# A change to a kernel

A Trainium2 kernel in raw Bass. Each change is traced through the code before it is run; then its result is given, and at the end why.

## The inputs

The reference program's inputs, by name, type and shape:

~~~text
x: float32 [4, 512, 256]
ctx_1024: float32 [4, 1601, 256]
mask_S2_ik0: int32 [1601]
L0_xattn_qkv_w: float32 [768, 256]
L0_xattn_proj_w: float32 [256, 256]
L0_xattn_proj_b: float32 [256]
L0_ffn_ln1_g: float32 [256]
L0_ffn_ln1_b: float32 [256]
L0_ffn_w_qkv: float32 [256, 768]
L0_ffn_b_qkv: float32 [768]
L0_ffn_w_o: float32 [256, 256]
L0_ffn_b_o: float32 [256]
L0_ffn_ln2_g: float32 [256]
L0_ffn_ln2_b: float32 [256]
L0_ffn_gate_w: float32 [256, 8]
L0_ffn_gate_b: float32 [8]
L0_ffn_W1: float32 [8, 256, 1024]
L0_ffn_b1: float32 [8, 1024]
L0_ffn_W2: float32 [8, 1024, 256]
L0_ffn_b2: float32 [8, 256]
~~~

## The kernel

This version passes the check below. Parts that the changes do not touch are left out, as marked.

~~~python
from contextlib import ExitStack
import numpy as np
import concourse.bass as bass
from concourse import mybir
P = 128
F32 = mybir.dt.float32
F32R = mybir.dt.float32r
I32 = mybir.dt.int32
U32 = mybir.dt.uint32
ALU = mybir.AluOpType
ACT = mybir.ActivationFunctionType
AX = mybir.AxisListType.X
PASSES = ((1, 0), (0, 1), (0, 0))
def xattn_moe_kernel(nc, x, ctx_in, mask, qkv_w, proj_w, proj_b, ln1_g, ln1_b, w_qkv, b_qkv, w_o, b_o,
                     ln2_g, ln2_b, gate_w, gate_b, W1, b1, W2, b2, out):
    B, S, D = x.shape
    M = ctx_in.shape[1]
    E, _, DFF = W1.shape
    DC = D // P
    NT = S // P
# ... lines 21 to 26 left out
    FT = DFF // P
    NB = B * NT
# ... lines 29 to 37 left out
    with ExitStack() as keep:
        def sb(name, shape, dt=F32, stack=keep):
            return stack.enter_context(nc.sbuf_tensor(name, shape, dt))
        PS = keep.enter_context(nc.psum_tensor("banks", [P, 8, 512], F32))
        def bank(i):
            return PS[:, i, :]
        ident = sb("ident", [P, P])
# ... lines 45 to 50 left out
        Wg_s = sb("gate_s", [P, 2, DC, E], F32R)
        b2_sb = sb("b2_sb", [E, D])
# ... lines 53 to 55 left out
        gb_row = sb("gate_b_row", [P, E])
        iota_e = sb("iota_e", [P, E])
        cols = sb("cols", [P, 4, DC])
# ... lines 59 to 67 stand in the diff
            nc.all_engine_barrier()
        def semaphores(stack, names):
            made = {n: stack.enter_context(nc.semaphore(n)) for n in names.split()}
            return made, list(made.values())
        def chain(eng, sem):
            count = [0]
            def step(ins):
                count[0] += 1
                ins.then_inc(sem, 1)
                eng.wait_ge(sem, count[0])
            return step
        def product(pe, out_ap, lhsT, rhs, k_chunks, first=True, last=True):
            n = 0
            for k in range(k_chunks):
                for a, b in PASSES:
                    ins = pe.matmul(out_ap, lhsT(a, k), rhs(b, k), start=first and n == 0,
                                    stop=last and n == 3 * k_chunks - 1)
                    n += 1
            return ins
        with ExitStack() as st:
            wq_raw = sb("wq_raw", [P, 3 * DC, D], stack=st)
            pj_raw = sb("pj_raw", [P, DC, D], stack=st)
            wqkv_raw = sb("wqkv_raw", [P, DC, 3 * D], stack=st)
            wo_raw = sb("wo_raw", [P, DC, D], stack=st)
            wg_raw = sb("wg_raw", [P, DC, E], stack=st)
# ... lines 93 to 99 stand in the diff
                    loads = [
                        (wq_raw[:, :, :], qkv_w.rearrange("(c p) d -> p c d", p=P)),
                        (pj_raw[:, :, :], proj_w.rearrange("(c p) d -> p c d", p=P)),
                        (b1_rows[:, :], b1.rearrange("e (f p) -> (e f) p", p=P)),
                        (wqkv_raw[:, :, :], w_qkv.rearrange("(c p) n -> p c n", p=P)),
                        (wo_raw[:, :, :], w_o.rearrange("(c p) n -> p c n", p=P)),
                        (wg_raw[:, :, :], gate_w.rearrange("(c p) e -> p c e", p=P)),
# ... lines 107 to 112 stand in the diff
                    vectors = [
                        (b2_sb[:, :], b2),
                        (pb_row[:, :], bcast_rows(proj_b, D)),
                        (bo_row[:, :], bcast_rows(b_o, D)),
                        (bv_row[:, :], bcast_rows(b_qkv[2 * D:3 * D], D)),
                        (gb_row[:, :], bcast_rows(gate_b, E)),
# ... lines 119 to 121 left out
                    ] + [(cols[:, n, :], v.rearrange("(c p) -> p c", p=P))
                         for n, v in enumerate((ln1_g, ln1_b, ln2_g, ln2_b))]
                    for dst, src in vectors:
                        act.dma_start(dst, src, allow_slow_non_contiguous=True).then_inc(s["v_loaded"], 16)
                    for n, dst in enumerate([M_s] * DC + [WvT_s] * DC + [PT_s] * DC):
                        act.wait_ge(s["w_psum"], n + 1)
                        act.activation(dst[:, 0, n % DC, :], PS[:, n, 0:D], ACT.Copy).then_inc(s["w_hi"], 1)
                    act.wait_ge(s["w_psum"], 3 * DC + 1)
                    act.activation(b1_col[:, :], PS[:, 6, 0:E * FT], ACT.Copy)
                    act.wait_ge(s["v_loaded"], 16 * len(vectors))
# ... lines 132 to 143 stand in the diff
                @block.tensor
                def _(pe):
                    pe.wait_ge(s["ident_ready"], 1)
                    pe.wait_ge(s["w_loaded"], 96)
                    for c in range(DC):
                        for k in range(DC):
                            ins = pe.matmul(PS[:, c, 0:D], wq_raw[:, k, c * P:(c + 1) * P], wq_raw[:, DC + k, :],
                                            start=k == 0, stop=k == DC - 1)
                        ins.then_inc(s["w_psum"], 1)
                    for raw, base, b0 in ((wq_raw, 2 * DC, DC), (pj_raw, 0, 2 * DC)):
                        for c in range(DC):
                            for k in range(DC):
                                ins = pe.transpose(PS[:, b0 + c, k * P:(k + 1) * P],
                                                   raw[:, base + k, c * P:(c + 1) * P], ident[:, :])
                            ins.then_inc(s["w_psum"], 1)
                    pe.transpose(PS[:, 6, 0:E * FT], b1_rows[:, :], ident[0:E * FT, 0:E * FT]).then_inc(s["w_psum"], 1)
# ... lines 160 to 165 stand in the diff
                                          ALU.subtract)
                    for n, (dst, src) in enumerate(((Wqkv_s, wqkv_raw), (Wo_s, wo_raw), (Wg_s, wg_raw))):
                        dve.wait_ge(s["raw_hi"], n + 1)
                        dve.tensor_tensor(dst[:, 1], src[:, :, :], dst[:, 0].bitcast(F32), ALU.subtract)
                    dve.wait_ge(s["v_loaded"], 16 * 12)
                    for p, c0, c1 in ((P, 0, MT - 1), (ML, MT - 1, MT)):
                        own(dve.tensor_copy(mask_f[0:p, c0:c1], mask_i[0:p, c0:c1]))
                        dve.tensor_scalar(mask01[0:p, c0:c1], mask_f[0:p, c0:c1], 0.0, None, ALU.not_equal)
            clear(every)
        with ExitStack() as bs:
# ... lines 176 to 180 left out
            def layer_norm(dve, own, src, dst, stats_ready, rstd_ready, n):
# ... lines 182 to 185 left out
                dve.tensor_scalar(veps[:, :], mv[:, :, 1], EPS, None, ALU.add).then_inc(stats_ready, 1)
                dve.wait_ge(rstd_ready, n)
                for t in range(NT):
                    ins = dve.tensor_scalar(dst[:, t, :], src[:, t, :], mv[:, t, 0:1], rstd[:, t:t + 1],
# ... lines 190 to 194 left out
            with nc.Fori(0, B) as b:
                with ExitStack() as st:
# ... lines 197 to 212 left out
                    s, every = semaphores(st, "xq_in ctx_in xr_in stats inv xn_ready own cT_ps cT_hi cT_lo cm_hi cm_lo "
# ... lines 214 to 218 left out
                    with nc.Block() as block:
                        @block.sync
                        def _(sp):
                            sp.dma_start(xq[:, :, :], xb.rearrange("(t p) d -> p t d", p=P)).then_inc(s["xq_in"], 16)
                            sp.dma_start(cn[:, 0:MT - 1, :], cb[0:(MT - 1) * P, :].rearrange("(t p) d -> p t d", p=P))\
                                .then_inc(s["ctx_in"], 16)
                            sp.dma_start(cn[0:ML, MT - 1, :], cb[(MT - 1) * P:M, :]).then_inc(s["ctx_in"], 16)
                            sp.dma_start(xr[:, :, :].rearrange("p (c r) d -> p c r d", r=2),
                                         xb.rearrange("(c p r) d -> p c r d", p=P, r=2)).then_inc(s["xr_in"], 16)
                            sp.wait_ge(s["xr_in"], 16)
                        @block.gpsimd
                        def _(pool):
                            inverse_root(pool, s["stats"], s["inv"], 1)
                            pool.wait_ge(s["ctx_in"], 32)
                            for t in range(MT):
                                m = mrows(t)
                                pool.tensor_scalar(cm[0:m, 0, t, :], cn[0:m, t, :], mask01[0:m, t:t + 1], None,
                                                   ALU.mult).then_inc(s["cm_hi"], 1)
                            pool.wait_ge(s["xr_in"], 16)
                            for t in range(NT):
                                pool.tensor_tensor(xr[:, t, :], xr[:, t, :], pb_row[:, :], ALU.add).then_inc(s["xr_ready"], 1)
# ... lines 240 to 355 left out
                        def _(dve):
# ... lines 357 to 408 left out
                            for r in range(2):
                                for c in range(DC):
                                    dve.wait_ge(s["y_ps"], 2 * r + c + 1)
# ... lines 412 to 414 left out
                with ExitStack() as st:
                    h0 = sb("h0", [P, NT, D], stack=st)
                    hn = sb("h_norm", [P, NT, D], stack=st)
                    h32 = sb("h_t32", [P, DC, S], stack=st)
                    hT = sb("h_ts", [P, 2, DC, S], F32R, stack=st)
# ... lines 420 to 431 left out
                    x2 = late[:, 1, 2:4, :].rearrange("p a (b d) -> p (a b) d", d=D)
# ... lines 433 to 435 left out
                    ti = sb("top_index", [P, NT, 8], U32, stack=st)
                    tf = sb("top_index_f", [P, NT, 8], stack=st)
# ... lines 438 to 440 left out
                    w1c = sb("top_w1", [P, NT], stack=st)
                    w2c = sb("top_w2", [P, NT], stack=st)
                    wa = sb("w_first", [P, NT, E], stack=st)
                    wb = sb("w_second", [P, NT, E], stack=st)
                    wT = sb("w_t", [E, S], stack=st)
# ... lines 446 to 452 stand in the diff
                        return i // NT, i % NT
                    def t_unit(j):
                        return j // (4 * NT), (j // 4) % NT, j % 4
                    with nc.Block() as block:
                        @block.sync
                        def _(sp):
                            sp.wait_ge(s["ones_ready"], 1)
                            sp.wait_ge(s["qk_lo"], 2 * DC)
                            heads = P // DK
                            for hh in range(heads):
                                row = 64 * (hh % 2)
                                at = hh // 2
                                for base, dst, copies in ((0, Qs, (0, 1, 0)), (DC, Ks, (0, 0, 1))):
                                    for n, part in enumerate(copies):
                                        sp.dma_start(
                                            dst[row + n * DK:row + (n + 1) * DK, at:at + heads // 2 * (DC - 1) + 1:heads // 2, :]
                                            .bitcast(F32),
                                            qk[hh * DK:(hh + 1) * DK, part, base:base + DC, :].bitcast(F32)).then_inc(s["stacked"], 16)
                            for g in range(HG):
                                sp.wait_ge(s["m_lo"], g + 1)
                                for h in range(4):
                                    row = 64 * (h % 2) + 3 * DK
# ... lines 475 to 484 stand in the diff
                            inverse_root(pool, s["stats"], s["inv"], 1)
                            pool.memset(va[:, :, :, DK:32], 1.0)
                            inverse_root(pool, s["stats"], s["inv"], 2)
                            pool.wait_ge(s["h0_ready"], 1)
                            for t in range(NT):
                                pool.tensor_tensor(h0[:, t, :], h0[:, t, :], bo_row[:, :], ALU.add).then_inc(s["h0b"], 1)
                            inverse_root(pool, s["stats"], s["inv"], 3)
                        @block.tensor
                        def _(pe):
                            def turn(src, b0, done):
                                for c in range(DC):
                                    for t in range(NT):
                                        ins = pe.transpose(PS[:, b0 + c, t * P:(t + 1) * P],
                                                           src[:, t, c * P:(c + 1) * P], ident[:, :])
                                    ins.then_inc(done, 1)
                            pe.wait_ge(s["hn_ready"], 1)
                            turn(hn, 0, s["hT_ps"])
                            pe.wait_ge(s["hT_lo"], DC)
                            for n in range(2 * DC):
                                product(pe, bank(2 + n), lambda a, k: Wqkv_s[:, a, k, n * P:(n + 1) * P],
                                        lambda a, k: hT[:, a, k, :], DC).then_inc(s["qk_ps"], 1)
# ... lines 506 to 510 left out
                            def pv(u):
# ... lines 512 to 515 left out
                                for h in range(4):
                                    ins = pe.matmul(PS[32 * h:32 * h + 32, 6, :], va[:, kt, 4 * g + h, :],
                                                    pb[:, u % pe_ring, h, :], start=kt == 0, stop=kt == NT - 1)
                                ins.then_inc(s["pv_done"], 1)
                            for i in range(UNITS + LAG + 8):
# ... lines 521 to 527 left out
                                if i % 16 == 2 and 1 <= i // 16 <= HG:
# ... lines 529 to 532 left out
                                    for qt in range(NT):
                                        ins = pe.transpose(PS[0:4, 7, qt * P:(qt + 1) * P], mx[:, qt, 4 * g:4 * g + 4],
# ... lines 535 to 618 left out
                        def _(dve):
# ... lines 620 to 646 left out
                            for i in range(UNITS):
                                h, qt = s_unit(i)
                                dve.wait_ge(s["s_ps"], i + 1)
                                dve.tensor_reduce(mx[:, qt, h:h + 1], bank(i % 3), AX, ALU.max).then_inc(s["s_max"], 1)
# ... lines 651 to 664 left out
                            dve.wait_ge(s["h0b"], NT)
# ... lines 666 to 669 left out
                            dve.engine_nop().then_inc(s["h2_ready"], 1)
# ... lines 671 to 679 left out
                            own(dve.tensor_copy(tf[:, :, :], ti[:, :, :]))
                            dve.tensor_tensor(dd[:, :], top[:, :, 1], top[:, :, 0], ALU.subtract).then_inc(s["d_ready"], 1)
                            dve.wait_ge(s["e_ready"], 1)
                            own(dve.tensor_scalar(sm[:, :], e2[:, :], 1.0, None, ALU.add))
                            own(dve.reciprocal(w1c[:, :], sm[:, :]))
                            own(dve.tensor_tensor(w2c[:, :], e2[:, :], w1c[:, :], ALU.mult))
                            for t in range(NT):
                                own(dve.tensor_scalar(wa[:, t, :], iota_e[:, :], tf[:, t, 0:1], w1c[:, t:t + 1],
                                                      ALU.is_equal, ALU.mult))
# ... lines 689 to 822 stand in the diff
def kernel(**inputs):
    import numpy as _np
# ... lines 825 to 837 left out
~~~

## The check

Each version is built for the chip and then run in the instruction-level simulator with its race detector on. The run must end, and the outputs must be finite and agree with the reference within bounds. A version can fail by a data race, a semaphore race, a deadlock, NaN or inf, wrong values, a read of memory that it has not written, or a refusal by the build. The simulator fills memory that was never written with NaN and refuses most reads of bytes that still belong to an earlier tile.

## Change 1, to the kernel above

~~~diff
--- before.py
+++ after.py
@@ -59,9 +59,20 @@
         bqk_col = sb("bqk_col", [P, 2 * DC])
         mask01 = sb("mask01", [P, MT])
         b1_col = sb("b1_col", [P, E * FT])
-        acc = sb("acc", [P, NB, D])
-        ew = sb("expert_weight", [P, NB, E])
-        hT_s = sb("h_t", [P, 2, DC, B * S], F32R)
+        tri = sb("before", [P, P])
+        ones = sb("ones", [P, P])
+        pick = sb("pick", [P, 2, NB, E])
+        gate = sb("gate", [P, 2, NB])
+        h_rows = nc.dram_tensor("h_rows", (NB * P, D), F32).ap()
+        base_rows = nc.dram_tensor("base_rows", (NB * P, D), F32).ap()
+        BT = 2 * P
+        BODY = 8
+        NBLK = -(-(2 * NB * P // BT + E - 1) // BODY) * BODY
+        sorted_in = nc.dram_tensor("sorted_in", ((NBLK + 1) * BT, D), F32).ap()
+        sorted_out = nc.dram_tensor("sorted_out", (NBLK * BT, D), F32).ap()
+        zeroed = keep.enter_context(nc.semaphore("zeroed"))
+        ZR = (NBLK + 1) * BT // P
+        ZC = ZR // 5
         def clear(sems):
             for s in sems:
                 nc.sync.sem_clear(s)
@@ -93,7 +104,8 @@
             mask_i = sb("mask_i", [P, MT], I32, stack=st)
             mask_f = sb("mask_f", [P, MT], stack=st)
             b1_rows = sb("b1_rows", [E * FT, P], stack=st)
-            s, every = semaphores(st, "w_loaded ident_zero ident_ready w_psum w_hi w_lo raw_hi v_loaded own")
+            zeros = sb("zeros", [P, ZC, D], stack=st)
+            s, every = semaphores(st, "w_loaded ident_zero ident_ready w_psum w_hi w_lo raw_hi v_loaded own zero_ready tri_one")
             with nc.Block() as block:
                 @block.sync
                 def _(sp):
@@ -107,6 +119,11 @@
                     ]
                     for dst, src in loads:
                         sp.dma_start(dst, src).then_inc(s["w_loaded"], 16)
+                    sp.wait_ge(s["zero_ready"], 1)
+                    zv = sorted_in.rearrange("(p r) d -> p r d", p=P)
+                    for z in range(0, ZR, ZC):
+                        sp.dma_start(zv[:, z:z + ZC, :], zeros[:, :, :]).then_inc(zeroed, 16)
+                    sp.wait_ge(zeroed, 16 * 5)
                     sp.wait_ge(s["w_loaded"], 16 * len(loads))
                 @block.scalar
                 def _(act):
@@ -132,12 +149,16 @@
                 @block.gpsimd
                 def _(pool):
                     pool.memset(ident[:, :], 0.0).then_inc(s["ident_zero"], 1)
+                    pool.memset(ones[:, :], 1.0).then_inc(s["tri_one"], 1)
                     pool.memset(halves[:, :], -0.5)
                     for e in range(E):
                         pool.memset(iota_e[:, e:e + 1], float(e))
                     pool.wait_ge(s["ident_zero"], 1)
                     pool.affine_select(out=ident[:, :], in_=ident[:, :], compare_op=ALU.not_equal, fill=1.0,
                                        base=0, pattern=[[-1, P]], channel_multiplier=1).then_inc(s["ident_ready"], 1)
+                    pool.wait_ge(s["tri_one"], 1)
+                    pool.affine_select(out=tri[:, :], in_=ones[:, :], compare_op=ALU.is_gt, fill=0.0,
+                                       base=0, pattern=[[1, P]], channel_multiplier=-1)
                     pool.wait_ge(s["w_loaded"], 96)
                     for dst, src in ((Wqkv_s, wqkv_raw), (Wo_s, wo_raw), (Wg_s, wg_raw)):
                         pool.tensor_copy(dst[:, 0], src[:, :, :]).then_inc(s["raw_hi"], 1)
@@ -160,6 +181,7 @@
                 @block.vector
                 def _(dve):
                     own = chain(dve, s["own"])
+                    dve.memset(zeros[:, :, :], 0.0).then_inc(s["zero_ready"], 1)
                     for n, dst in enumerate([M_s] * DC + [WvT_s] * DC + [PT_s] * DC):
                         dve.wait_ge(s["w_hi"], n + 1)
                         dve.tensor_tensor(dst[:, 1, n % DC, :], PS[:, n, 0:D], dst[:, 0, n % DC, :].bitcast(F32),
@@ -446,7 +468,7 @@
                     s, every = semaphores(st, "stats inv hn_ready own hT_ps h32_ready hT_hi hT_lo qk_ps qk_hi qk_lo v_ps v_ready "
                                               "ones_ready stacked s_ps s_max m_ps m_hi m_lo m_rows st_ps p_ready pv_done o_ps "
                                               "oT_ready on_ps on_ready oS_ps oS_hi oS_lo x2_ps x2_ready h2_ready h2T_ps lg_ps "
-                                              "d_ready e_ready w_ready wT_ps wT_ready bias_ps h0_ready h0b stored hT_kept")
+                                              "d_ready e_ready w_ready wT_ps wT_ready bias_ps h0_ready h0b stored base_ready")
                     LAG = 24
                     UNITS = H * NT
                     def s_unit(i):
@@ -475,10 +497,13 @@
                                     sp.dma_start(Qs[row:row + 2, (4 * g + h) // 2, :].bitcast(F32),
                                                  m2[h:h + 1, g, :, :].bitcast(F32))\
                                         .then_inc(s["m_rows"], 16)
-                            sp.wait_ge(s["hT_lo"], 2 * DC)
-                            sp.dma_start(hT_s[:, :, :, bass.ds(b * S, S)].rearrange("p a c n -> p (a c) n").bitcast(F32),
-                                         hT[:, :, :, :].rearrange("p a c n -> p (a c) n").bitcast(F32)).then_inc(s["hT_kept"], 16)
-                            sp.wait_ge(s["hT_kept"], 16)
+                            sp.wait_ge(s["h2_ready"], 1)
+                            sp.dma_start(h_rows[bass.ds(b * S, S), :].rearrange("(t p) d -> p t d", p=P), hn[:, :, :])\
+                                .then_inc(s["stored"], 16)
+                            sp.wait_ge(s["base_ready"], NT)
+                            sp.dma_start(base_rows[bass.ds(b * S, S), :].rearrange("(t p) d -> p t d", p=P), x2[:, :, :])\
+                                .then_inc(s["stored"], 16)
+                            sp.wait_ge(s["stored"], 32)
                         @block.gpsimd
                         def _(pool):
                             pool.memset(Ks[:, :, :].bitcast(F32), 1.0).then_inc(s["ones_ready"], 1)
@@ -689,134 +714,314 @@
                                 own(dve.tensor_scalar(wb[:, t, :], iota_e[:, :], tf[:, t, 1:2], w2c[:, t:t + 1],
                                                       ALU.is_equal, ALU.mult))
                             own(dve.tensor_tensor(wa[:, :, :], wa[:, :, :], wb[:, :, :], ALU.add))
-                            dve.tensor_copy(ew[:, bass.ds(b * NT, NT), :], wa[:, :, :]).then_inc(s["w_ready"], 1)
+                            dve.engine_nop().then_inc(s["w_ready"], 1)
+                            for k, w in enumerate((w1c, w2c)):
+                                dve.tensor_copy(gate[:, k, bass.ds(b * NT, NT)], w[:, :])
+                                for t in range(NT):
+                                    own(dve.tensor_scalar(wb[:, t, :], iota_e[:, :], tf[:, t, k:k + 1], None, ALU.is_equal))
+                                own(dve.tensor_copy(pick[:, k, bass.ds(b * NT, NT), :], wb[:, :, :]))
                             for t in range(NT):
                                 dve.wait_ge(s["bias_ps"], t + 1)
-                                dve.tensor_tensor(acc[:, bass.ds(b * NT + t, 1), :].rearrange("p a d -> p (a d)"),
-                                                  PS[:, t, 0:D], x2[:, t, :], ALU.add)
+                                dve.tensor_tensor(x2[:, t, :], PS[:, t, 0:D], x2[:, t, :], ALU.add)\
+                                    .then_inc(s["base_ready"], 1)
                     clear(every)
-        with ExitStack() as st:
-            w1r = sb("w1_raw", [P, DC, DFF], stack=st)
-            w2r = sb("w2_raw", [P, FT, D], stack=st)
-            w1s = sb("w1_s", [P, 2, 2, DC, DFF], F32R, stack=st)
-            w2s = sb("w2_s", [P, 2, 2, FT, D], F32R, stack=st)
-            RING = 3
-            hid = sb("hid", [P, RING, 512], stack=st)
-            hs = sb("hid_s", [P, RING, 2, 512], F32R, stack=st)
-            ewc = sb("ew_now", [P, NB, 2], stack=st)
-            b1c = sb("b1_now", [P, 2 * FT], stack=st)
-            s, every = semaphores(st, "w_in w_split own cols_ready hid_ps hid_ready hid_hi hid_lo used y_ps y_read stored w_hi")
-            TB = B * S // 512
-            UNITS = 2 * TB * FT
-            def load(sp, e):
-                sp.dma_start(w1r[:, :, :], W1[e].rearrange("a (c p) f -> p (a c) f", p=P)).then_inc(s["w_in"], 16)
-                sp.dma_start(w2r[:, :, :], W2[e].rearrange("a (c p) d -> p (a c) d", p=P)).then_inc(s["w_in"], 16)
-            def split(pool, buf, n):
-                pool.wait_ge(s["w_in"], 32 * n)
-                pool.tensor_copy(w1s[:, buf, 0], w1r[:, :, :]).then_inc(s["w_hi"], 1)
-                pool.tensor_copy(w2s[:, buf, 0], w2r[:, :, :]).then_inc(s["w_hi"], 1)
-                pool.wait_ge(s["w_hi"], 2 * n)
-                pool.tensor_tensor(w1s[:, buf, 1], w1r[:, :, :], w1s[:, buf, 0].bitcast(F32), ALU.subtract)\
-                    .then_inc(s["w_split"], 1)
-                pool.tensor_tensor(w2s[:, buf, 1], w2r[:, :, :], w2s[:, buf, 0].bitcast(F32), ALU.subtract)\
-                    .then_inc(s["w_split"], 1)
-            with nc.Block() as block:
-                @block.sync
-                def _(sp):
-                    load(sp, slice(0, 1))
-                @block.gpsimd
-                def _(pool):
-                    split(pool, 0, 1)
-            clear(every)
-            with nc.Fori(0, E // 2) as pair:
+        with ExitStack() as est:
+            slot = sb("slot", [P, 2, NB], U32, stack=est)
+            block_expert = sb("block_expert", [P, NBLK + 1], I32, stack=est)
+            with ExitStack() as st:
+                hx = sb("h_all", [P, NB, D], stack=st)
+                both = sb("picked", [P, NB, E], stack=st)
+                tot = sb("tile_totals", [P, NB, E], stack=st)
+                pos = sb("position", [P, NB, E], stack=st)
+                run = sb("tiles_before", [P, NB + 1, E], stack=st)
+                nblk = sb("blocks_of", [P, E], stack=st)
+                end = sb("block_end", [P, E], stack=st)
+                beg = sb("first_row", [P, E], stack=st)
+                num = sb("block_number", [P, NBLK + 1], stack=st)
+                eb = sb("expert_of", [P, NBLK + 1], stack=st)
+                sl = sb("slot_terms", [P, 2, NB, E], stack=st)
+                sf = sb("slot_f", [P, 2, NB], stack=st)
+                s, every = semaphores(st, "h_in own picked_ready rank_ps num_ready slot_ready scattered")
                 with nc.Block() as block:
                     @block.sync
                     def _(sp):
-                        load(sp, bass.ds(2 * pair + 1, 1))
-                        sp.wait_ge(s["w_split"], 2)
-                        load(sp, bass.ds((2 * pair + 2) % E, 1))
-                        sp.wait_ge(s["w_in"], 64)
+                        sp.dma_start(hx[:, :, :], h_rows.rearrange("(t p) d -> p t d", p=P)).then_inc(s["h_in"], 16)
                     @block.gpsimd
                     def _(pool):
-                        split(pool, 1, 1)
-                        pool.wait_ge(s["y_read"], 4 * TB)
-                        split(pool, 0, 2)
+                        for j in range(NBLK + 1):
+                            ins = pool.memset(num[:, j:j + 1], float(j))
+                        ins.then_inc(s["num_ready"], 1)
+                        pool.wait_ge(s["h_in"], 16)
+                        pool.wait_ge(s["slot_ready"], 1)
+                        for t in range(NB):
+                            for k in range(2):
+                                pool.indirect_dma_start(
+                                    out=sorted_in[:, :], out_offset=bass.IndirectOffsetOnAxis(ap=slot[:, k, t:t + 1], axis=0),
+                                    in_=hx[:, t, :], in_offset=None).then_inc(s["scattered"], 16)
+                        pool.wait_ge(s["scattered"], 32 * NB)
                     @block.tensor
                     def _(pe):
-                        def hidden(u):
-                            k, tb, f = u // (TB * FT), u // FT % TB, u % FT
-                            if u == TB * FT:
-                                pe.wait_ge(s["w_split"], 2)
-                            if u >= 4:
-                                pe.wait_ge(s["hid_ready"], u - 3)
-                            product(pe, bank(u % 4), lambda a, c: w1s[:, k, a, c, f * P:(f + 1) * P],
-                                    lambda a, c: hT_s[:, a, c, tb * 512:(tb + 1) * 512], DC).then_inc(s["hid_ps"], 1)
-                        def outputs(u):
-                            k, f = u // (TB * FT), u % FT
-                            pe.wait_ge(s["hid_lo"], u + 1)
-                            if f == 0 and u:
-                                pe.wait_ge(s["y_read"], 4 * (u // FT))
-                            for t in range(4):
-                                for n, (a, c) in enumerate(PASSES):
-                                    ins = pe.matmul(PS[:, 4 + t, 0:D], hs[:, u % RING, a, t * P:(t + 1) * P],
-                                                    w2s[:, k, c, f, :], start=f == 0 and n == 0,
-                                                    stop=f == FT - 1 and n == 2)
-                                if f == FT - 1:
-                                    ins.then_inc(s["y_ps"], 1)
-                                elif t == 3:
-                                    ins.then_inc(s["used"], 1)
-                        for u in range(UNITS + 2):
-                            if u < UNITS:
-                                hidden(u)
-                            if u >= 2:
-                                outputs(u - 2)
-                    def free(eng, u):
-                        v = u - RING
-                        if v % FT == FT - 1:
-                            eng.wait_ge(s["y_ps"], 4 * (v // FT + 1))
-                        else:
-                            eng.wait_ge(s["used"], v // FT * (FT - 1) + v % FT + 1)
-                    @block.scalar
-                    def _(act):
-                        act.wait_ge(s["cols_ready"], 1)
-                        for u in range(UNITS):
-                            k, f = u // (TB * FT), u % FT
-                            act.wait_ge(s["hid_ps"], u + 1)
-                            if u >= RING:
-                                act.wait_ge(s["hid_lo"], u - RING + 1)
-                            act.activation(hid[:, u % RING, :], bank(u % 4), ACT.Relu,
-                                           bias=b1c[:, k * FT + f:k * FT + f + 1]).then_inc(s["hid_ready"], 1)
-                            if u >= RING:
-                                free(act, u)
-                            act.wait_ge(s["hid_ready"], u + 1)
-                            act.activation(hs[:, u % RING, 0, :], hid[:, u % RING, :], ACT.Copy).then_inc(s["hid_hi"], 1)
-                    def add_block(dve, n):
-                        k, tb = n // TB, n % TB
-                        for t in range(4):
-                            i = 4 * tb + t
-                            dve.wait_ge(s["y_ps"], 4 * n + t + 1)
-                            dve.scalar_tensor_tensor(out=acc[:, i, :], in0=PS[:, 4 + t, 0:D], scalar=ewc[:, i, k:k + 1],
-                                                     in1=acc[:, i, :], op0=ALU.mult, op1=ALU.add).then_inc(s["y_read"], 1)
+                        pe.wait_ge(s["picked_ready"], 1)
+                        flat = both[:, :, :].rearrange("p t e -> p (t e)")
+                        pe.matmul(PS[:, 0, 0:NB * E], tri[:, :], flat, start=True, stop=True)
+                        pe.matmul(PS[:, 1, 0:NB * E], ones[:, :], flat, start=True, stop=True).then_inc(s["rank_ps"], 1)
                     @block.vector
                     def _(dve):
                         own = chain(dve, s["own"])
-                        own(dve.tensor_copy(ewc[:, :, :], ew[:, :, bass.ds(2 * pair, 2)]))
-                        dve.tensor_copy(b1c[:, :], b1_col[:, bass.ds(2 * FT * pair, 2 * FT)]).then_inc(s["cols_ready"], 1)
-                        for u in range(UNITS):
-                            k, tb, f = u // (TB * FT), u // FT % TB, u % FT
-                            dve.wait_ge(s["hid_hi"], u + 1)
-                            dve.tensor_tensor(hs[:, u % RING, 1, :], hid[:, u % RING, :],
-                                              hs[:, u % RING, 0, :].bitcast(F32), ALU.subtract).then_inc(s["hid_lo"], 1)
-                            if f == 1 and u > FT:
-                                add_block(dve, u // FT - 1)
-                        add_block(dve, 2 * TB - 1)
+                        dve.tensor_tensor(both[:, :, :], pick[:, 0], pick[:, 1], ALU.add).then_inc(s["picked_ready"], 1)
+                        own(dve.memset(run[:, 0, :], 0.0))
+                        dve.wait_ge(s["rank_ps"], 1)
+                        own(dve.tensor_copy(tot[:, :, :].rearrange("p t e -> p (t e)"), PS[:, 1, 0:NB * E]))
+                        for t in range(NB):
+                            own(dve.tensor_tensor(run[:, t + 1, :], run[:, t, :], tot[:, t, :], ALU.add))
+                        own(dve.tensor_scalar(nblk[:, :], run[:, NB, :], 0.0, None, ALU.is_gt))
+                        for j in range(1, NB * P // BT):
+                            own(dve.scalar_tensor_tensor(out=nblk[:, :], in0=run[:, NB, :], scalar=float(j * BT),
+                                                         in1=nblk[:, :], op0=ALU.is_gt, op1=ALU.add))
+                        own(dve.tensor_copy(end[:, 0:1], nblk[:, 0:1]))
+                        for e in range(1, E):
+                            own(dve.tensor_tensor(end[:, e:e + 1], end[:, e - 1:e], nblk[:, e:e + 1], ALU.add))
+                        own(dve.tensor_tensor(beg[:, :], end[:, :], nblk[:, :], ALU.subtract))
+                        own(dve.tensor_scalar(beg[:, :], beg[:, :], float(BT), None, ALU.mult))
+                        own(dve.tensor_tensor(pos[:, :, :].rearrange("p t e -> p (t e)"), PS[:, 0, 0:NB * E],
+                                              run[:, 0:NB, :].rearrange("p t e -> p (t e)"), ALU.add))
+                        own(dve.tensor_tensor(pos[:, :, :], pos[:, :, :], beg[:, :].unsqueeze(1).to_broadcast([P, NB, E]),
+                                              ALU.add))
+                        for k in range(2):
+                            own(dve.tensor_tensor(sl[:, k], pos[:, :, :], pick[:, k], ALU.mult))
+                            own(dve.tensor_reduce(sf[:, k, :], sl[:, k], AX, ALU.add))
+                        dve.tensor_copy(slot[:, :, :], sf[:, :, :]).then_inc(s["slot_ready"], 1)
+                        dve.wait_ge(s["num_ready"], 1)
+                        own(dve.tensor_scalar(eb[:, :], num[:, :], end[:, 0:1], None, ALU.is_ge))
+                        for e in range(1, E - 1):
+                            own(dve.scalar_tensor_tensor(out=eb[:, :], in0=num[:, :], scalar=end[:, e:e + 1],
+                                                         in1=eb[:, :], op0=ALU.is_ge, op1=ALU.add))
+                        dve.tensor_copy(block_expert[:, :], eb[:, :])
                 clear(every)
-            with nc.Block() as block:
-                @block.sync
-                def _(sp):
-                    sp.dma_start(out.rearrange("b (c p r) d -> p (b c) r d", p=P, r=2),
-                                 acc[:, :, :].rearrange("p (c r) d -> p c r d", r=2)).then_inc(s["stored"], 16)
-                    sp.wait_ge(s["stored"], 16)
+            with ExitStack() as st:
+                w1r = sb("w1_raw", [P, DC, DFF], stack=st)
+                w2r = sb("w2_raw", [P, FT, D], stack=st)
+                w1s = sb("w1_s", [P, 2, 2, DC, DFF], F32R, stack=st)
+                w2s = sb("w2_s", [P, 2, 2, FT, D], F32R, stack=st)
+                b1c = sb("b1_now", [P, 2, FT], stack=st)
+                xs = sb("sorted_x", [P, 2, BT // P, D], stack=st)
+                x32 = sb("sorted_x_t32", [P, DC, BT], stack=st)
+                xT = sb("sorted_x_t", [P, 2, 2, DC, BT], F32R, stack=st)
+                RING = 3
+                hid = sb("hid", [P, RING, BT], stack=st)
+                hs = sb("hid_s", [P, RING, 2, BT], F32R, stack=st)
+                ys = sb("sorted_y", [P, 2, BT // P, D], stack=st)
+                s, every = semaphores(st, "w_in x_in w1_hi w1_lo w2_hi w2_lo xT_ps x32_ready xT_hi xT_lo hid_ps hid_ready "
+                                          "hid_hi hid_lo used y_ps y_ready y_stored")
+                TT = BT // P
+                PIECE = DC * DFF // 4
+                def expert_of(sp, j):
+                    return sp.value_load(block_expert[0:1, bass.ds(j, 1)], min_val=0, max_val=E - 1)
+                def load_weights(sp, e, buf):
+                    sp.dma_start(w1r[:, :, :], W1[bass.ds(e, 1)].rearrange("a (c p) f -> p (a c) f", p=P))\
+                        .then_inc(s["w_in"], 16)
+                    sp.dma_start(w2r[:, :, :], W2[bass.ds(e, 1)].rearrange("a (c p) d -> p (a c) d", p=P))\
+                        .then_inc(s["w_in"], 16)
+                    sp.dma_start(b1c[:, buf, :], b1_col[:, bass.ds(e * FT, FT)]).then_inc(s["w_in"], 16)
+                def load_x(sp, j, buf):
+                    sp.dma_start(xs[:, buf], sorted_in[bass.ds(j * BT, BT), :].rearrange("(t p) d -> p t d", p=P))\
+                        .then_inc(s["x_in"], 16)
+                def piece(ap, i):
+                    return ap.rearrange("p c f -> p (c f)")[:, i * PIECE:(i + 1) * PIECE]
+                def w1_high(act, buf, i):
+                    act.activation(piece(w1s[:, buf, 0], i), piece(w1r[:, :, :], i), ACT.Copy).then_inc(s["w1_hi"], 1)
+                def w1_low(dve, buf, i, n):
+                    dve.wait_ge(s["w1_hi"], n)
+                    dve.tensor_tensor(piece(w1s[:, buf, 1], i), piece(w1r[:, :, :], i),
+                                      piece(w1s[:, buf, 0], i).bitcast(F32), ALU.subtract).then_inc(s["w1_lo"], 1)
+                def w2_split(pool, buf, n):
+                    pool.wait_ge(s["w_in"], 48 * n)
+                    pool.tensor_copy(w2s[:, buf, 0], w2r[:, :, :]).then_inc(s["w2_hi"], 1)
+                    pool.wait_ge(s["w2_hi"], n)
+                    pool.tensor_tensor(w2s[:, buf, 1], w2r[:, :, :], w2s[:, buf, 0].bitcast(F32), ALU.subtract)\
+                        .then_inc(s["w2_lo"], 1)
+                with nc.Block() as block:
+                    @block.sync
+                    def _(sp):
+                        load_weights(sp, expert_of(sp, 0), 0)
+                        load_x(sp, 0, 0)
+                        sp.wait_ge(s["x_in"], 16)
+                    @block.gpsimd
+                    def _(pool):
+                        w2_split(pool, 0, 1)
+                    @block.scalar
+                    def _(act):
+                        act.wait_ge(s["w_in"], 48)
+                        for i in range(4):
+                            w1_high(act, 0, i)
+                    @block.vector
+                    def _(dve):
+                        for i in range(4):
+                            w1_low(dve, 0, i, i + 1)
+                clear(every)
+                with nc.Fori(0, NBLK // BODY) as it:
+                    with nc.Block() as block:
+                        @block.sync
+                        def _(sp):
+                            def store(k):
+                                sp.wait_ge(s["y_ready"], TT * (k + 1))
+                                sp.dma_start(sorted_out[bass.ds((it * BODY + k) * BT, BT), :]
+                                             .rearrange("(t p) d -> p t d", p=P), ys[:, k % 2]).then_inc(s["y_stored"], 16)
+                            for k in range(BODY):
+                                if k:
+                                    sp.wait_ge(s["w1_lo"], 4 * k)
+                                    sp.wait_ge(s["w2_lo"], k)
+                                    sp.wait_ge(s["used"], k * FT)
+                                load_weights(sp, expert_of(sp, it * BODY + k + 1), (k + 1) % 2)
+                                if k:
+                                    sp.wait_ge(s["xT_ps"], k)
+                                load_x(sp, it * BODY + k + 1, (k + 1) % 2)
+                                if k:
+                                    store(k - 1)
+                            store(BODY - 1)
+                            sp.wait_ge(s["x_in"], 16 * BODY)
+                            sp.wait_ge(s["y_stored"], 16 * BODY)
+                        @block.gpsimd
+                        def _(pool):
+                            for k in range(BODY):
+                                if k:
+                                    pool.wait_ge(s["used"], k * FT)
+                                w2_split(pool, (k + 1) % 2, k + 1)
+                        @block.tensor
+                        def _(pe):
+                            def turn(k):
+                                if k:
+                                    pe.wait_ge(s["x_in"], 16 * k)
+                                    pe.wait_ge(s["x32_ready"], DC * k)
+                                for c in range(DC):
+                                    for t in range(TT):
+                                        ins = pe.transpose(PS[:, 7, c * BT + t * P:c * BT + (t + 1) * P],
+                                                           xs[:, k % 2, t, c * P:(c + 1) * P], ident[:, :])
+                                ins.then_inc(s["xT_ps"], 1)
+                            def hidden(u):
+                                k, f = u // FT, u % FT
+                                if f == 0:
+                                    pe.wait_ge(s["xT_lo"], DC * (k + 1))
+                                    if k:
+                                        pe.wait_ge(s["w1_lo"], 4 * k)
+                                        pe.wait_ge(s["w2_lo"], k)
+                                if u >= RING:
+                                    pe.wait_ge(s["hid_ready"], u - RING + 1)
+                                product(pe, PS[:, u % RING, 0:BT], lambda a, c: w1s[:, k % 2, a, c, f * P:(f + 1) * P],
+                                        lambda a, c: xT[:, k % 2, a, c, :], DC).then_inc(s["hid_ps"], 1)
+                            def outputs(u):
+                                k, f = u // FT, u % FT
+                                pe.wait_ge(s["hid_lo"], u + 1)
+                                if f == 0 and k >= 2:
+                                    pe.wait_ge(s["y_ready"], TT * (k - 1))
+                                for t in range(TT):
+                                    for n, (a, c) in enumerate(PASSES):
+                                        ins = pe.matmul(PS[:, 3 + 2 * (k % 2) + t, 0:D], hs[:, u % RING, a, t * P:(t + 1) * P],
+                                                        w2s[:, k % 2, c, f, :], start=f == 0 and n == 0,
+                                                        stop=f == FT - 1 and n == 2)
+                                ins.then_inc(s["used"], 1)
+                            turn(0)
+                            for u in range(BODY * FT + 2):
+                                if u < BODY * FT:
+                                    hidden(u)
+                                    if u % FT == 3 and u // FT + 1 < BODY:
+                                        turn(u // FT + 1)
+                                if u >= 2:
+                                    outputs(u - 2)
+                        @block.scalar
+                        def _(act):
+                            def x_high(k, c):
+                                act.wait_ge(s["xT_ps"], k + 1)
+                                if k:
+                                    act.wait_ge(s["xT_lo"], DC * (k - 1) + c + 1)
+                                act.activation(x32[:, c, :], PS[:, 7, c * BT:(c + 1) * BT], ACT.Identity,
+                                               bias=cols[:, 3, c:c + 1], scale=cols[:, 2, c:c + 1])\
+                                    .then_inc(s["x32_ready"], 1)
+                                act.wait_ge(s["x32_ready"], DC * k + c + 1)
+                                if k >= 2:
+                                    act.wait_ge(s["used"], (k - 1) * FT)
+                                act.activation(xT[:, k % 2, 0, c, :], x32[:, c, :], ACT.Copy).then_inc(s["xT_hi"], 1)
+                            for c in range(DC):
+                                x_high(0, c)
+                            for u in range(BODY * FT):
+                                k, f = u // FT, u % FT
+                                act.wait_ge(s["hid_ps"], u + 1)
+                                if u >= RING:
+                                    act.wait_ge(s["hid_lo"], u - RING + 1)
+                                act.activation(hid[:, u % RING, :], PS[:, u % RING, 0:BT], ACT.Relu,
+                                               bias=b1c[:, k % 2, f:f + 1]).then_inc(s["hid_ready"], 1)
+                                if u >= RING:
+                                    act.wait_ge(s["used"], u - RING + 1)
+                                act.wait_ge(s["hid_ready"], u + 1)
+                                act.activation(hs[:, u % RING, 0, :], hid[:, u % RING, :], ACT.Copy).then_inc(s["hid_hi"], 1)
+                                if 2 <= f < 6:
+                                    if f == 2:
+                                        act.wait_ge(s["w_in"], 48 * (k + 1))
+                                        if k:
+                                            act.wait_ge(s["used"], k * FT)
+                                    w1_high(act, (k + 1) % 2, f - 2)
+                                if f >= 6 and k + 1 < BODY:
+                                    x_high(k + 1, f - 6)
+                        @block.vector
+                        def _(dve):
+                            def x_low(k, c):
+                                dve.wait_ge(s["xT_hi"], DC * k + c + 1)
+                                dve.tensor_tensor(xT[:, k % 2, 1, c, :], x32[:, c, :], xT[:, k % 2, 0, c, :].bitcast(F32),
+                                                  ALU.subtract).then_inc(s["xT_lo"], 1)
+                            def keep_y(k):
+                                dve.wait_ge(s["used"], (k + 1) * FT)
+                                if k >= 2:
+                                    dve.wait_ge(s["y_stored"], 16 * (k - 1))
+                                for t in range(TT):
+                                    dve.tensor_copy(ys[:, k % 2, t, :], PS[:, 3 + 2 * (k % 2) + t, 0:D])\
+                                        .then_inc(s["y_ready"], 1)
+                            for c in range(DC):
+                                x_low(0, c)
+                            for u in range(BODY * FT):
+                                k, f = u // FT, u % FT
+                                dve.wait_ge(s["hid_hi"], u + 1)
+                                dve.tensor_tensor(hs[:, u % RING, 1, :], hid[:, u % RING, :],
+                                                  hs[:, u % RING, 0, :].bitcast(F32), ALU.subtract).then_inc(s["hid_lo"], 1)
+                                if f == 2 and k:
+                                    keep_y(k - 1)
+                                if 2 <= f < 6:
+                                    w1_low(dve, (k + 1) % 2, f - 2, 4 * k + f - 1)
+                                if f >= 6 and k + 1 < BODY:
+                                    x_low(k + 1, f - 6)
+                            keep_y(BODY - 1)
+                    clear(every)
+            with ExitStack() as st:
+                base = sb("base", [P, NB, D], stack=st)
+                yg = sb("expert_rows", [P, NB, 2, D], stack=st)
+                s, every = semaphores(st, "base_in own stored out_ready")
+                got = [st.enter_context(nc.semaphore(f"rows_in_{t}")) for t in range(NB)]
+                ov = out.rearrange("b (c p r) d -> p (b c) r d", p=P, r=2)
+                with nc.Block() as block:
+                    @block.sync
+                    def _(sp):
+                        sp.dma_start(base[:, :, :], base_rows.rearrange("(t p) d -> p t d", p=P)).then_inc(s["base_in"], 16)
+                        for t in range(0, NB, 2):
+                            sp.wait_ge(s["out_ready"], t + 2)
+                            sp.dma_start(ov[:, t // 2], base[:, t:t + 2, :]).then_inc(s["stored"], 16)
+                        sp.wait_ge(s["stored"], 16 * NB // 2)
+                    @block.gpsimd
+                    def _(pool):
+                        for t in range(NB):
+                            for k in range(2):
+                                pool.indirect_dma_start(
+                                    out=yg[:, t, k, :], out_offset=None, in_=sorted_out[:, :],
+                                    in_offset=bass.IndirectOffsetOnAxis(ap=slot[:, k, t:t + 1], axis=0))\
+                                    .then_inc(got[t], 16)
+                    @block.vector
+                    def _(dve):
+                        own = chain(dve, s["own"])
+                        dve.wait_ge(s["base_in"], 16)
+                        for t in range(NB):
+                            dve.wait_ge(got[t], 32)
+                            own(dve.scalar_tensor_tensor(out=base[:, t, :], in0=yg[:, t, 0, :], scalar=gate[:, 0, t:t + 1],
+                                                         in1=base[:, t, :], op0=ALU.mult, op1=ALU.add))
+                            dve.scalar_tensor_tensor(out=base[:, t, :], in0=yg[:, t, 1, :], scalar=gate[:, 1, t:t + 1],
+                                                     in1=base[:, t, :], op0=ALU.mult, op1=ALU.add).then_inc(s["out_ready"], 1)
 _INS = ['x', 'ctx_1024', 'mask_S2_ik0', 'L0_xattn_qkv_w', 'L0_xattn_proj_w', 'L0_xattn_proj_b', 'L0_ffn_ln1_g',
         'L0_ffn_ln1_b', 'L0_ffn_w_qkv', 'L0_ffn_b_qkv', 'L0_ffn_w_o', 'L0_ffn_b_o', 'L0_ffn_ln2_g', 'L0_ffn_ln2_b',
         'L0_ffn_gate_w', 'L0_ffn_gate_b', 'L0_ffn_W1', 'L0_ffn_b1', 'L0_ffn_W2', 'L0_ffn_b2']
~~~

### Trace

1. The diff in order.
- Allocations: `acc`, `ew`, `hT_s` go. `tri`, `ones`, `pick`, `gate`, four DRAM tensors and the semaphore `zeroed` come.
- Setup block: `zeros`, its DMAs, `zero_ready`, `tri_one`.
- Batch loop: `hT_kept` becomes `base_ready`. SP stores `hn` and `x2`. DVE writes `gate` and `pick`, and updates `x2` in place.
- Tail: the expert-pair loop is replaced by a routing block (banks 0 and 1), a weight preload, a block loop (banks 0-7, many semaphores), and a gather and output block.

2. Shapes. The code fixes FT = 8 (`2 <= f < 6`, then `f >= 6` with `f - 6`) and DC = 2, so D = 256. With NT = 4 and B = 4, NB is 16 and E is 8. Then `NBLK` = ceil(23/8)*8 = 24, `ZR` = 50, `ZC` = 10. Five DMAs cover rows 0-49 exactly, and `zeroed` is awaited at its total, 80. `zeros` takes 10 KiB while 48 KiB of `acc` and `hT_s` goes. The block loop's tensors are near 107 KiB, so space is no question.

3. Is `tri` right? `ones` is awaited through `tri_one`. The select keeps 1 where j - p > 0, so `tri[p, j]` is 1 for p < j. As `lhsT` it counts the picks of earlier partitions, an exclusive rank. Right.

4. Batch loop. Does `w_ready` on an `engine_nop` come too early? The add into `wa` is inside `own(...)`, so it has completed. `wb` is rewritten afterwards, each write under `own`, and nothing printed elsewhere reads it. `hn` is stored after `h2_ready`; the lines of the second norm are left out. `x2` is stored after `base_ready` reaches 4. `stored` is awaited at 32, its total. Rows use `(t p)` on both store and reload, and `out` keeps the old `(c p r)` view. Closed.

5. Routing. Each expert has at most 2048 rows, so comparisons at 0, 256, ..., 1792 give ceil(n/256). Block totals are at most 16 + 7 = 23. `end`, `beg`, `pos` and `sf` are each chained by `own`. `eb` sums seven comparisons, so it stays in 0..7, and index 24 exists. The last `memset` of `num` carries the signal; completion needs all cores, and each core works in order, so the earlier ones are done. Slots are unique, so the scatters hit distinct rows. `scattered` is awaited at 512 = 32 DMAs * 16, the total. The zero fill was awaited before that.

6. Preload. `w_in` 48 = three DMAs. ACT splits w1, DVE waits on `w1_hi`, Pool splits w2, and SP awaits `x_in` 16. `clear(every)` follows the block. Closed.

7. Block loop, weights. SP at k=1 waits `w1_lo` 4, `w2_lo` 1, `used` 8, then overwrites `w1r`, `w2r` and `b1c[:, 0]`. Unit 7's output has run, so its Relu has read `b1c`. The splits imply that `w_in` 48 was seen whole, so 96 cannot be met by a mixture. At k=7, `used` 56 and `w1_lo` 28 hold likewise. ACT writes `w1s` buffer (k+1)%2 after `used` 8k, so block k-1 is finished with it.

8. Does `x_in` mix? `load_x` at step k is issued after `used` 8k. `turn(k)` runs at u = 8(k-1)+3 and waits `x_in` 16k, before `outputs(8k-1)` at u = 8k+1. So earlier loads were fully observed. `xT_ps` k frees the buffer. The last load reads block 24, rows 6144-6399 of 6400.

9. Rings. Hidden banks 0-2: unit u waits `hid_ready` u-2, so unit u-3 has been read. `hs` is freed by `used` u-2. `hid` is freed by `hid_lo` u-2. Bank 7: `turn(k)` waits `x32_ready` 2k. Banks 3-6: `outputs` of block k waits `y_ready` 2(k-1), which is `keep_y(k-2)`. No engine pair meets in a bank. For progress, PE reaches `outputs(8k+7)` at u = 8k+9, while DVE asks for it only after unit 8k+10. No cycle appears.

10. `ys` has two buffers. Is the wait for reuse sound? DVE has `if k >= 2: dve.wait_ge(s["y_stored"], 16 * (k - 1))`. SP has `sp.wait_ge(s["y_ready"], TT * (k + 1))`, then the store with `.then_inc(s["y_stored"], 16)`.
- `keep_y(0)` gives `y_ready` 2, and SP issues store 0 from `ys[:, 0]` at its step 1.
- `keep_y(1)` gives 4, and SP issues store 1 from `ys[:, 1]` at its step 2.
- `keep_y(2)` waits `y_stored` >= 16, then overwrites `ys[:, 0]`.
SP's waits before store 1 are `w1_lo` 8, `w2_lo` 2, `used` 16, `xT_ps` 2 and `y_ready` 4. None concerns `y_stored`, so store 0 may be unfinished when store 1 starts. The 16 can then be made of increments from both.

11. Could the queue close this? DMAs from SP run on 16 engines that finish independently. The Trainium skill on DMA says that completion is not FIFO per issuing engine, and that two DMAs in flight on one semaphore let a threshold pass before the earlier has landed. A middle trip repeats it: `keep_y(5)` waits 64 with stores 0-4 issued, and store 4 can supply part of the count. At `keep_y(7)`, 96 is asked with stores 0-6 issued. SP's own wait of 128 is a total and sound, but it comes last. The data behind it is exposed too: `ys[:, 0]` may be rewritten while store 0 reads it. The distance of a block of compute makes this unlikely in time, but no wait orders it.

12. Output block. Each tile has its own `got[t]`, two DMAs, awaited at 32. `base` is chained by `own`, then `out_ready`. `stored` is awaited at 128 = 8 * 16. `slot` lives in `est`. All of `sorted_out` is written before the gather. Sound.

13. Weighing. Arithmetic, indices, banks and progress hold. The one open place is `y_stored`: a partial count awaited while two stores share the semaphore. It is structural in every trip from k = 2. The ambiguous wait is met before the data hazard it hides, so a semaphore race is the forecast. The remaining doubt is whether the detector treats stores of one queue as ordered.

Verdict before the run: it fails with a semaphore race (chance of passing: 35 in 100).

### Result

The version passed the check.

## Why change 1 passed

A near version failed with a semaphore race:

~~~text
SemaphoreRace: DVE (I-4973) waits for semaphore $221 rows_in_0 >= 32, which can be met by Pool (I-4875) (incremented it to 16), Pool (I-4878) (incremented it to 32) and also by Pool (I-4923) (incremented it to 80), Pool (I-4926) (incremented it to 96): on hardware the wait may pass after either.
~~~

From that version to this one:

~~~diff
--- before.py
+++ after.py
@@ -995,5 +995,5 @@
                 yg = sb("expert_rows", [P, NB, 2, D], stack=st)
                 s, every = semaphores(st, "base_in own stored out_ready")
-                got = [st.enter_context(nc.semaphore(f"rows_in_{t}")) for t in range(4)]
+                got = [st.enter_context(nc.semaphore(f"rows_in_{t}")) for t in range(NB)]
                 ov = out.rearrange("b (c p r) d -> p (b c) r d", p=P, r=2)
                 with nc.Block() as block:
@@ -1012,5 +1012,5 @@
                                     out=yg[:, t, k, :], out_offset=None, in_=sorted_out[:, :],
                                     in_offset=bass.IndirectOffsetOnAxis(ap=slot[:, k, t:t + 1], axis=0))\
-                                    .then_inc(got[t % 4], 16)
+                                    .then_inc(got[t], 16)
                     @block.vector
                     def _(dve):
@@ -1018,5 +1018,5 @@
                         dve.wait_ge(s["base_in"], 16)
                         for t in range(NB):
-                            dve.wait_ge(got[t % 4], 32 * (t // 4 + 1))
+                            dve.wait_ge(got[t], 32)
                             own(dve.scalar_tensor_tensor(out=base[:, t, :], in0=yg[:, t, 0, :], scalar=gate[:, 0, t:t + 1],
                                                          in1=base[:, t, :], op0=ALU.mult, op1=ALU.add))
~~~

Each tile `t` of the gather has its own `got[t]`. Only two `indirect_dma_start` calls add to it, and `dve.wait_ge(got[t], 32)` asks for their full total, so no other gather can meet the wait.

The near version used `got[t % 4]`. The gathers are issued back to back, so later tiles could raise `rows_in_0` while tile 0 was still awaited at 32. The message names the later increments to 80 and 96, which by count are tile 8's. Why it omits 48 and 64 is not shown. The rule is in the message, and in the Trainium skill on DMA: where transfers in flight share a semaphore, and nothing orders the later increments after the wait or after the counted ones, a wait for less than their full total can pass before the earlier one has landed.

The other exposed place is `y_stored`, where two stores can be in flight. Before `keep_y(2)`, DVE has waited `hid_hi` 27. ACT reached that only after `act.wait_ge(s["w_in"], 48 * (k + 1))` at k=2, which is 144. That includes the weight loads SP issued after store 0. Stores and the two big loads span 128 partitions, hence 16 engines. The skill says a semaphore increment lands only after every earlier write from its SDMA engine, so store 0 and its 16 are in. The same distance holds up to `keep_y(7)`. Whether the checker reasons this way is not shown.

On a chip. No chip run of this version is shown, and a pass in the simulator leaves that open.

The trace in hindsight. Steps 10 and 11 went wrong. Step 10 listed SP's waits before store 1 and stopped at "None concerns `y_stored`". It did not list what DVE had already passed before `dve.wait_ge(s["y_stored"], 16 * (k - 1))`. Step 11's "no wait orders it" assumed that only a wait on `y_stored` could do so. The printed ACT line `act.wait_ge(s["w_in"], 48 * (k + 1))`, reached at u = 18 with 144, covers loads issued after store 0 and precedes `hid_hi` 27, which DVE awaits at u = 26. With the strongly ordered increment described by the Trainium skill, store 0 is finished there. Store 1 may still be in flight, but the 16 no longer depends on it.

Step 11's skill warning about shared semaphores is true, yet its condition, that the earlier DMA may be unfinished, was not tested. The passing version has these lines, so the suspected fault was not one the checker reports. Step 13 carried the same error into the forecast when it called the `y_stored` wait ambiguous in every trip from k = 2. Step 12 closed the gather correctly, though without weighing it as the risky place.

To carry over. When DMAs of one stream share a semaphore and a partial count is awaited, check whether a full wait on a later DMA of the same queue, over the same 16 engines, already lies before that wait. Gathers issued back to back with no such wait, and with nothing else that orders the later increments after the wait or after the counted ones, need a semaphore for each awaited group.
